# A change to a kernel

A Trainium2 kernel in raw Bass. Each change is traced through the code before it is run; then its result is given, and at the end why.

## The inputs

From the reference program:

~~~python
kernel_name = 'mk_macaron_d1_jaxref_r8_f661d2'
_drawn_inputs = setup_inputs
def setup_inputs(seed: int=0):
    np.random.seed(seed)
    _w = jnp.asarray
    def _L0_attn_setup():
        import jax, jax.numpy as jnp
        import numpy as np
        W_SEG = 256
        R = 4
        H = 16
        key = jax.random.key(seed)
        k0, k1, k2 = jax.random.split(key, 3)
        B, S, Hid = (2, 1024, 128)
        X = jax.random.normal(k0, (B, S, Hid), dtype=jnp.float32)
        Wq = jax.random.normal(k1, (Hid, Hid), dtype=jnp.float32) * 0.02
        bq = jnp.zeros((Hid,), jnp.float32)
        Wkv = jax.random.normal(k2, (Hid, 2 * Hid), dtype=jnp.float32) * 0.02
        bkv = jnp.zeros((2 * Hid,), jnp.float32)
        return {'X': X, 'Wq': Wq, 'bq': bq, 'Wkv': Wkv, 'bkv': bkv}
    _L0_attn_in = _L0_attn_setup()
    def _L0_ffn_setup():
        import jax, jax.numpy as jnp
        import numpy as np
        B, S, D, H, E = (4, 256, 128, 512, 8)
        key = jax.random.key(seed)
        ks = jax.random.split(key, 8)
        s_d = 1.0 / np.sqrt(D)
        s_h = 1.0 / np.sqrt(H)
        return {'x': jax.random.normal(ks[0], (B, S, D), dtype=jnp.float32), 'gate_w': jax.random.uniform(ks[1], (E, D), jnp.float32, -s_d, s_d), 'gate_b': jax.random.uniform(ks[2], (E,), jnp.float32, -s_d, s_d), 'w1': jax.random.uniform(ks[3], (E, H, D), jnp.float32, -s_d, s_d), 'b1': jax.random.uniform(ks[4], (E, H), jnp.float32, -s_d, s_d), 'w2': jax.random.uniform(ks[5], (E, D, H), jnp.float32, -s_h, s_h), 'b2': jax.random.uniform(ks[6], (E, D), jnp.float32, -s_h, s_h)}
    _L0_ffn_in = _L0_ffn_setup()
    _d = {'L0_attn_X': _L0_attn_in['X'], 'L0_attn_Wq': _L0_attn_in['Wq'], 'L0_attn_bq': _L0_attn_in['bq'], 'L0_attn_Wkv': _L0_attn_in['Wkv'], 'L0_attn_bkv': _L0_attn_in['bkv'], 'L0_ffn_gate_w': _L0_ffn_in['gate_w'], 'L0_ffn_gate_b': _L0_ffn_in['gate_b'], 'L0_ffn_w1': _L0_ffn_in['w1'], 'L0_ffn_b1': _L0_ffn_in['b1'], 'L0_ffn_w2': _L0_ffn_in['w2'], 'L0_ffn_b2': _L0_ffn_in['b2']}
    _x0 = _d['L0_attn_X']
    _d['L0_attn_X'] = jax.random.normal(jax.random.fold_in(jax.random.key(seed), 1), (32, 256, 128), dtype=_x0.dtype)
    del _x0
    return _d
def setup_inputs(seed=0):
    import zlib
    import numpy as np
    out = dict(_drawn_inputs(seed))
    spreads = {'L0_attn_bq': (0.0, 0.8), 'L0_attn_bkv': (0.0, 0.1)}
    factors = {'L0_attn_Wq': 8.0, 'L0_attn_Wkv': 2.919}
    for name, (base, spread) in spreads.items():
        noise = np.random.default_rng([zlib.crc32(name.encode()), seed]).standard_normal(out[name].shape)
        drawn = base * np.exp(spread * noise) if base else spread * noise
        out[name] = jnp.asarray(drawn.astype(out[name].dtype))
    for name, factor in factors.items():
        out[name] = (out[name] * factor).astype(out[name].dtype)
    return out
~~~

## The kernel

This version passes the check below.

~~~python
from contextlib import ExitStack
import numpy as np
import concourse.bass as bass
from concourse import mybir
ALU = mybir.AluOpType
ACT = mybir.ActivationFunctionType
AX = mybir.AxisListType
F32 = mybir.dt.float32
BF16 = mybir.dt.bfloat16
I32 = mybir.dt.int32
U32 = mybir.dt.uint32
P = 128
HEADS, HEAD_DIM, R = 16, 8, 4
CLASS_HEADS = HEADS // R
CLASS_CH = CLASS_HEADS * HEAD_DIM
ROWS = CLASS_HEADS // 2
C_IDENT, C_TRI, C_IOTA, C_LOWER, C_HEAD, C_END = 0, 128, 256, 264, 336, 340
def shape_constants(experts):
    c = np.zeros((P, C_END), np.float32)
    k = np.arange(P)
    c[:, C_IDENT:C_IDENT + P] = k[:, None] == k[None, :]
    c[:, C_TRI:C_TRI + P] = k[:, None] < k[None, :]
    e = np.arange(experts)
    c[:, C_IOTA:C_IOTA + experts] = e - experts
    c[:, C_LOWER:C_LOWER + (experts + 1) * experts] = (e[None, :] < np.arange(experts + 1)[:, None]).reshape(1, -1)
    c[:, C_HEAD:C_HEAD + CLASS_HEADS] = (k[:, None] % CLASS_CH) // HEAD_DIM == np.arange(CLASS_HEADS)[None, :]
    return c
def macaron_kernel(nc, x, w_qkv, b_qkv, gate_w, gate_b, w1, b1, w2, b2, consts, out):
    TOKENS, D = x.shape
    E = gate_w.shape[1]
    HID = w1.shape[2]
    HC = HID // P
    CHUNKS = TOKENS // (P * R)
    SMALL = CHUNKS * 3 // 8
    LARGE = CHUNKS - SMALL
    groups = {(0, 0): (0, SMALL, 0), (0, 1): (SMALL, LARGE, 1), (1, 0): (0, LARGE, 1), (1, 1): (LARGE, SMALL, 0)}
    phases = list(groups)
    norms = {("attn", 0): (0, SMALL), ("attn", 1): (SMALL, LARGE - SMALL), ("attn", 2): (LARGE, SMALL)}
    norms.update({("ffn",) + k: v[:2] for k, v in groups.items()})
    TG_MAX = LARGE * R
    QUAD = 4
    SEQ = P // 2
    AHEAD = 2
    MIN_TILES = [n * R for n in (SMALL, LARGE)]
    MAX_TILES = [n + E for n in MIN_TILES]
    LOADED_TILES = [-(-(n + AHEAD) // QUAD) * QUAD for n in MAX_TILES]
    ROWS_CAP = [n * P for n in LOADED_TILES]
    EPS = 1e-5
    FILLS, SPARES = 4, 2
    FILL = [n * D // P // FILLS for n in ROWS_CAP]
    SCALE = float(1.0 / np.sqrt(HEAD_DIM))
    QKV = 3 * CLASS_CH
    sorted_in = [nc.dram_tensor(f"sorted_in{b}", (ROWS_CAP[b], D), F32, kind="Internal").ap() for b in range(2)]
    sorted_out = [nc.dram_tensor(f"sorted_out{b}", (MAX_TILES[b] * P, D), F32, kind="Internal").ap() for b in range(2)]
    x_chunks = x.rearrange("(c p r) d -> p c (r d)", p=P, r=R)
    out_chunks = out.rearrange("(c p r) d -> p c (r d)", p=P, r=R)
    with ExitStack() as ctx:
        def sb(name, shape, dt=F32):
            return ctx.enter_context(nc.sbuf_tensor(name, shape, dt))
        def sem(name):
            return ctx.enter_context(nc.semaphore(name))
        bank = [ctx.enter_context(nc.psum_tensor(f"bank{i}", [P, 512], F32)) for i in range(8)]
        cst = sb("cst", [P, C_END])
        ident = cst[:, C_IDENT:C_IDENT + P]
        expert_iota = cst[:, C_IOTA:C_IOTA + E]
        lower = cst[:, C_LOWER:C_LOWER + (E + 1) * E].rearrange("p (i e) -> p i e", e=E)
        head_mask = cst[:, C_HEAD:C_HEAD + CLASS_HEADS]
        tri = sb("tri", [P, P], BF16)
        ones = sb("ones", [P, P], BF16)
        w1_sb = sb("w1_sb", [P, E, HID])
        w2_sb = sb("w2_sb", [P, E, HC, D])
        b1_sb = sb("b1_sb", [P, E * HC])
        b2_sb = sb("b2_sb", [P, E, D])
        gate_sb = sb("gate_sb", [P, E])
        gate_b_sb = sb("gate_b_sb", [P, E])
        wqkv_sb = sb("wqkv_sb", [P, R, QKV])
        bqkv_sb = sb("bqkv_sb", [P, R, QKV])
        x_sb = sb("x_sb", [P, CHUNKS, R * D])
        xn_sb = sb("xn_sb", [P, CHUNKS, R, D])
        stats = {kind: sb(f"stats_{kind}", [P, TG_MAX, 6]) for kind in ("attn", "ffn")}
        mean = sb("mean", [P, TG_MAX])
        var = sb("var", [P, TG_MAX])
        diff = sb("diff", [P, TG_MAX])
        m2 = sb("m2", [P, TG_MAX])
        std = sb("std", [P, TG_MAX])
        rstd = sb("rstd", [P, TG_MAX])
        xnT = sb("xnT", [P, 2, R, P])
        logits = sb("logits", [P, TG_MAX, E])
        top = sb("top", [P, TG_MAX])
        hit = sb("hit", [P, TG_MAX, E])
        first = sb("first", [P, TG_MAX])
        onehot = sb("onehot", [P, TG_MAX, E], BF16)
        place = sb("place", [P, TG_MAX, E])
        tiles_i = sb("tiles_i", [P, E], I32)
        tiles_f = sb("tiles_f", [P, E])
        starts_m = sb("starts_m", [P, E + 1, E])
        starts_f = sb("starts_f", [P, E + 1])
        starts = {k: sb(f"starts_{k[0]}{k[1]}", [P, E + 1], I32) for k in phases}
        first_row = sb("first_row", [P, E + 1])
        rows_f = sb("rows_f", [P, TG_MAX])
        rows = {k: sb(f"rows_{k[0]}{k[1]}", [P, groups[k][1] * R], U32) for k in phases}
        zeros = sb("zeros", [P, max(FILL)])
        tiles = sb("tiles", [P, max(LOADED_TILES), D])
        x_stage = sb("x_stage", [P, D])
        xT = sb("xT", [P, P])
        hT = sb("hT", [P, HC, P])
        V_SLOTS = 3
        NEXT_NORM = 1
        qk = sb("qk", [P, 2, R, CLASS_CH])
        q_by_class = sb("q_by_class", [P, R, P])
        k_by_head = sb("k_by_head", [P, CLASS_HEADS, P])
        v_pairs = sb("v_pairs", [P, V_SLOTS, R, ROWS, 2, 2 * (HEAD_DIM + 1)])
        row_max = sb("row_max", [P, R * CLASS_HEADS])
        probs = sb("probs", [P, 2, R, CLASS_HEADS * SEQ])
        probsT = sb("probsT", [P, R * ROWS, P])
        inv_sum = sb("inv_sum", [P, R * CLASS_HEADS])
        attended = sb("attended", [P, R * CLASS_HEADS, HEAD_DIM])
        consts_loaded, weights_loaded = sem("consts_loaded"), sem("weights_loaded")
        XL = 8
        x_loaded = [sem(f"x_loaded{i}") for i in range(XL)]
        experts_loaded = sem("experts_loaded")
        zeros_ready = sem("zeros_ready")
        padded = [sem(f"padded{b}") for b in range(2)]
        spares_filled = sem("spares_filled")
        v_done = sem("v_done")
        consts_ready = sem("consts_ready")
        var_ready, std_ready = sem("var_ready"), sem("std_ready")
        xn_ready = sem("xn_ready")
        xnT_done, xnT_copied = sem("xnT_done"), sem("xnT_copied")
        logits_done, onehot_ready, ranks_done = sem("logits_done"), sem("onehot_ready"), sem("ranks_done")
        routed = sem("routed")
        scattered = {k: sem(f"scattered_{k[0]}{k[1]}") for k in phases}
        tiles_loaded = {k: sem(f"tiles_loaded_{k[0]}{k[1]}") for k in phases}
        x_staged = {k: sem(f"x_staged_{k[0]}{k[1]}") for k in phases}
        xT_done = {k: sem(f"xT_done_{k[0]}{k[1]}") for k in phases}
        xT_copied = {k: sem(f"xT_copied_{k[0]}{k[1]}") for k in phases}
        h_done = {k: sem(f"h_done_{k[0]}{k[1]}") for k in phases}
        relu_v = {k: sem(f"relu_v_{k[0]}{k[1]}") for k in phases}
        relu_a = {k: sem(f"relu_a_{k[0]}{k[1]}") for k in phases}
        y_done = {k: sem(f"y_done_{k[0]}{k[1]}") for k in phases}
        y_copied = {k: sem(f"y_copied_{k[0]}{k[1]}") for k in phases}
        y_stored = {k: sem(f"y_stored_{k[0]}{k[1]}") for k in phases}
        experts_done, pe_phases = sem("experts_done"), sem("pe_phases")
        gathered = [sem(f"gathered{c}") for c in range(CHUNKS)]
        qkv_done, qk_ready, v_ready = sem("qkv_done"), sem("qk_ready"), sem("v_ready")
        qT_done, q_ready, kT_done, k_ready = sem("qT_done"), sem("q_ready"), sem("kT_done"), sem("k_ready")
        scores_done, shifted, exp_done = sem("scores_done"), sem("shifted"), sem("exp_done")
        probsT_done, probsT_copied = sem("probsT_done"), sem("probsT_copied")
        ctx_done, ctx_used = sem("ctx_done"), sem("ctx_used")
        x_final, out_stored = sem("x_final"), sem("out_stored")
        block = ctx.enter_context(nc.Block())
        norm_order = [("ffn", 0, 0), ("ffn", 0, 1), ("attn", 0), ("attn", 1), ("ffn", 1, 0), ("attn", 2), ("ffn", 1, 1)]
        norm_base = {step: sum(norms[s][1] for s in norm_order[:i]) for i, step in enumerate(norm_order)}
        norm_phase = {step: i for i, step in enumerate(norm_order)}
        route_phase = {k: i for i, k in enumerate(phases)}
        attention_runs = [(0, LARGE), (LARGE, SMALL)]
        attn_base = {0: norm_base["attn", 0], LARGE: norm_base["attn", 2]}
        def expert_bounds(eng, k):
            top = MAX_TILES[groups[k][2]]
            return [eng.value_load(starts[k][0:1, e:e + 1], min_val=e, max_val=top) for e in range(E + 1)]
        @block.sync
        def _(sp):
            per = CHUNKS // XL
            for i in range(XL):
                sp.dma_start(x_sb[:, i * per:(i + 1) * per, :],
                             x_chunks[:, i * per:(i + 1) * per, :]).then_inc(x_loaded[i], 16)
            def pad(b):
                fill = sorted_in[b].rearrange("(n p k) d -> n p (k d)", p=P, n=FILLS)
                for n in range(FILLS):
                    sp.dma_start(fill[n], zeros[:, 0:FILL[b]]).then_inc(padded[b], 16)
            sp.wait_ge(zeros_ready, 1)
            pad(0)
            sp.dma_start(w1_sb[:], w1).then_inc(experts_loaded, 16)
            sp.dma_start(b1_sb[:], b1).then_inc(experts_loaded, 16)
            sp.dma_start(w2_sb[:], w2).then_inc(experts_loaded, 16)
            sp.dma_start(b2_sb[:], b2.partition_broadcast(P)).then_inc(experts_loaded, 16)
            pad(1)
            for b in range(2):
                spare = sorted_out[b][MIN_TILES[b] * P:MAX_TILES[b] * P, :].rearrange("(p k) d -> p (k d)", p=P)
                for n in range(SPARES):
                    w = spare.shape[1] // SPARES
                    sp.dma_start(spare[:, n * w:(n + 1) * w], zeros[:, 0:w]).then_inc(spares_filled, 16)
            def expert_io(k):
                _, chunks, b = groups[k]
                quads_in = sorted_in[b].rearrange("(m q p) d -> m p q d", p=P, q=QUAD)
                tiles_out = sorted_out[b].rearrange("(n p) d -> n p d", p=P)
                sp.wait_ge(scattered[k], 16 * chunks * R)
                total = sp.value_load(starts[k][0:1, E:E + 1], min_val=E, max_val=MAX_TILES[b])
                if k[0] == 0:
                    sp.wait_ge(spares_filled, 16 * 2 * SPARES)
                sp.dma_start(tiles[:, 0:QUAD, :], quads_in[0]).then_inc(tiles_loaded[k], 16)
                with sp.Fori(1, (total + (AHEAD + QUAD - 1)) // QUAD) as m:
                    sp.wait_ge(tiles_loaded[k], 16 * m)
                    sp.dma_start(tiles[:, bass.ds(QUAD * m, QUAD), :],
                                 quads_in[bass.ds(m, 1)]).then_inc(tiles_loaded[k], 16)
                with sp.Fori(0, total) as i:
                    sp.wait_ge(y_copied[k], i + 2)
                    sp.dma_start(tiles_out[bass.ds(i, 1)], tiles[:, bass.ds(i, 1), :]).then_inc(y_stored[k], 16)
                sp.wait_ge(y_stored[k], 16 * total)
                sp.sem_inc(experts_done, 1)
            for k in phases:
                expert_io(k)
            for c in range(CHUNKS):
                sp.wait_ge(x_final, c + 1)
                sp.dma_start(out_chunks[:, c, :], x_sb[:, c, :]).then_inc(out_stored, 16)
            sp.wait_ge(out_stored, 16 * CHUNKS)
        @block.gpsimd
        def _(pool):
            def scatter(k):
                at, chunks, b = groups[k]
                pool.wait_ge(routed, route_phase[k] + 1)
                pool.wait_ge(padded[b], 16 * FILLS)
                for t in range(chunks * R):
                    pool.indirect_dma_start(
                        out=sorted_in[b], out_offset=bass.IndirectOffsetOnAxis(ap=rows[k][:, t:t + 1], axis=0),
                        in_=xn_sb[:, at + t // R, t % R, :], in_offset=None).then_inc(scattered[k], 16)
            def gather(k):
                at, chunks, b = groups[k]
                pool.wait_ge(spares_filled, 16 * 2 * SPARES)
                pool.wait_ge(experts_done, route_phase[k] + 1)
                for t in range(chunks * R):
                    pool.indirect_dma_start(
                        out=xn_sb[:, at + t // R, t % R, :], out_offset=None, in_=sorted_out[b],
                        in_offset=bass.IndirectOffsetOnAxis(ap=rows[k][:, t:t + 1], axis=0),
                    ).then_inc(gathered[at + t // R], 16)
            for f in range(2):
                for g in range(2):
                    scatter((f, g))
                for g in range(2):
                    gather((f, g))
        @block.scalar
        def _(act):
            act.dma_start(cst[:], consts).then_inc(consts_loaded, 16)
            act.dma_start(gate_sb[:], gate_w).then_inc(weights_loaded, 16)
            act.dma_start(gate_b_sb[:], gate_b.partition_broadcast(P)).then_inc(weights_loaded, 16)
            act.dma_start(wqkv_sb[:], w_qkv).then_inc(weights_loaded, 16)
            act.dma_start(bqkv_sb[:], b_qkv.partition_broadcast(P)).then_inc(weights_loaded, 16)
            def deviation(step):
                act.wait_ge(var_ready, norm_phase[step] + 1)
                n = norms[step][1] * R
                nc.scalar.activation(std[:, 0:n], var[:, 0:n], ACT.Sqrt).then_inc(std_ready, 1)
            def copy_xnT(n):
                act.wait_ge(xnT_done, n + 1)
                nc.scalar.activation(xnT[:, n % 2, :, :], bank[0][:, :], ACT.Copy).then_inc(xnT_copied, 1)
            def experts(k):
                act.wait_ge(experts_loaded, 64)
                act.wait_ge(routed, route_phase[k] + 1)
                bounds = expert_bounds(act, k)
                def copy_xT(i):
                    act.wait_ge(xT_done[k], i + 1)
                    nc.scalar.activation(xT[:], bank[6][:, 0:P], ACT.Copy).then_inc(xT_copied[k], 1)
                copy_xT(0)
                for e in range(E):
                    with act.Fori(bounds[e], bounds[e + 1]) as i:
                        for c in range(1, HC, 2):
                            act.wait_ge(h_done[k], HC * i + c + 1)
                            nc.scalar.activation(hT[:, c, :], bank[c][:, 0:P], ACT.Relu,
                                                 bias=b1_sb[:, e * HC + c:e * HC + c + 1]).then_inc(relu_a[k], 1)
                        copy_xT(i + 1)
            def attention(at, chunks):
                base = attn_base[at]
                def split_q(j):
                    act.wait_ge(qT_done, at + j + 1)
                    for r in range(R):
                        s = slice(r * CLASS_CH, (r + 1) * CLASS_CH)
                        last = nc.scalar.activation(q_by_class[s, r, :], bank[2][s, 0:P], ACT.Copy)
                    last.then_inc(q_ready, 1)
                def softmax_exp(j):
                    n = at + j
                    for s in range(2):
                        act.wait_ge(shifted, 2 * n + s + 1)
                        part = probs[:, n % 2, 2 * s:2 * s + 2, :]
                        nc.scalar.activation(part, part, ACT.Exp, scale=SCALE).then_inc(exp_done, 1)
                def copy_probsT(j):
                    n = at + j
                    for s in range(2):
                        act.wait_ge(probsT_done, 2 * n + s + 1)
                        nc.scalar.activation(probsT[:, 4 * s:4 * s + 4, :], bank[6 + s][:, :],
                                             ACT.Copy).then_inc(probsT_copied, 1)
                copy_xnT(base)
                split_q(0)
                copy_xnT(base + 1)
                softmax_exp(0)
                split_q(1)
                for j in range(chunks):
                    if at == 0 and j == NEXT_NORM:
                        deviation(("attn", 1))
                    if j + 2 < chunks:
                        copy_xnT(base + j + 2)
                    copy_probsT(j)
                    if j + 2 < chunks:
                        split_q(j + 2)
                    if j + 1 < chunks:
                        softmax_exp(j + 1)
            def gate(k):
                step = ("ffn",) + k
                for j in range(norms[step][1]):
                    copy_xnT(norm_base[step] + j)
            deviation(("ffn", 0, 0))
            gate((0, 0))
            deviation(("ffn", 0, 1))
            gate((0, 1))
            experts((0, 0))
            experts((0, 1))
            act.wait_ge(consts_ready, 1)
            deviation(("attn", 0))
            attention(*attention_runs[0])
            deviation(("ffn", 1, 0))
            gate((1, 0))
            deviation(("attn", 2))
            attention(*attention_runs[1])
            deviation(("ffn", 1, 1))
            gate((1, 1))
            experts((1, 0))
            experts((1, 1))
        @block.vector
        def _(dve):
            count = [0]
            def done(ins):
                count[0] += 1
                return ins.then_inc(v_done, 1)
            def own():
                dve.wait_ge(v_done, count[0])
            nc.vector.memset(zeros[:], 0.0).then_inc(zeros_ready, 1)
            dve.wait_ge(consts_loaded, 16)
            done(nc.vector.tensor_copy(tri[:], cst[:, C_TRI:C_TRI + P]))
            done(nc.vector.memset(ones[:], 1.0))
            done(nc.vector.memset(q_by_class[:], 0.0))
            done(nc.vector.memset(v_pairs[:], 0.0))
            own()
            for h in range(2):
                s = slice(h * SEQ, (h + 1) * SEQ)
                at = h * (HEAD_DIM + 1) + HEAD_DIM
                for slot in range(V_SLOTS):
                    for r in range(R):
                        done(nc.vector.memset(v_pairs[s, slot, r, :, :, at:at + 1], 1.0))
            own()
            nc.vector.tensor_copy(probs[:, 0, 0, 0:1], ones[:, 0:1]).then_inc(consts_ready, 1)
            dve.wait_ge(weights_loaded, 64)
            def moments(step, c):
                for r in range(R):
                    t = (c - norms[step][0]) * R + r
                    done(nc.vector.bn_stats(stats[step[0]][:, t, :], x_sb[:, c, r * D:(r + 1) * D]))
            def normalise(step):
                at, chunks = norms[step]
                t = slice(0, chunks * R)
                st = stats[step[0]]
                own()
                me, mo = st[:, t, 1], st[:, t, 4]
                done(nc.vector.tensor_tensor(mean[:, t], me, mo, ALU.add))
                done(nc.vector.tensor_tensor(diff[:, t], me, mo, ALU.subtract))
                done(nc.vector.tensor_tensor(m2[:, t], st[:, t, 2], st[:, t, 5], ALU.add))
                own()
                done(nc.vector.tensor_scalar(mean[:, t], mean[:, t], 0.5, None, ALU.mult))
                done(nc.vector.tensor_tensor(diff[:, t], diff[:, t], diff[:, t], ALU.mult))
                done(nc.vector.tensor_scalar(m2[:, t], m2[:, t], 1.0 / D, EPS, ALU.mult, ALU.add))
                own()
                nc.vector.scalar_tensor_tensor(out=var[:, t], in0=diff[:, t], scalar=0.25, in1=m2[:, t],
                                               op0=ALU.mult, op1=ALU.add).then_inc(var_ready, 1)
                dve.wait_ge(std_ready, norm_phase[step] + 1)
                done(nc.vector.reciprocal(rstd[:, t], std[:, t]))
                own()
                for j in range(chunks):
                    for r in range(R):
                        i = j * R + r
                        last = nc.vector.tensor_scalar(xn_sb[:, at + j, r, :], x_sb[:, at + j, r * D:(r + 1) * D],
                                                       mean[:, i:i + 1], rstd[:, i:i + 1],
                                                       ALU.subtract, ALU.mult)
                    last.then_inc(xn_ready, 1)
            def route(k):
                n = route_phase[k]
                tg = groups[k][1] * R
                t = slice(0, tg)
                def per_expert(ap):
                    return ap.unsqueeze(1).to_broadcast([P, tg, E])
                def per_token(ap):
                    return ap[:, t].unsqueeze(2).to_broadcast([P, tg, E])
                dve.wait_ge(logits_done, n + 1)
                done(nc.vector.tensor_tensor(logits[:, t], bank[2][:, 0:tg * E].rearrange("p (t e) -> p t e", e=E),
                                             per_expert(gate_b_sb[:]), ALU.add))
                own()
                done(nc.vector.tensor_reduce(top[:, t], logits[:, t], AX.X, ALU.max))
                own()
                done(nc.vector.tensor_tensor(hit[:, t], logits[:, t], per_token(top), ALU.is_ge))
                own()
                done(nc.vector.tensor_tensor(hit[:, t], hit[:, t], per_expert(expert_iota), ALU.mult))
                own()
                done(nc.vector.tensor_reduce(first[:, t], hit[:, t], AX.X, ALU.min))
                own()
                nc.vector.tensor_tensor(onehot[:, t], per_expert(expert_iota), per_token(first),
                                        ALU.is_equal).then_inc(onehot_ready, 1)
                dve.wait_ge(ranks_done, n + 1)
                ranks = bank[3][:, 0:(tg + 1) * E].rearrange("p (t e) -> p t e", e=E)
                done(nc.vector.tensor_scalar(tiles_i[:], ranks[:, tg, :], float(P - 1), None, ALU.add))
                own()
                done(nc.vector.tensor_scalar(tiles_i[:], tiles_i[:], P.bit_length() - 1, None,
                                             ALU.arith_shift_right))
                own()
                done(nc.vector.tensor_scalar(tiles_f[:], tiles_i[:], 1.0, None, ALU.max))
                own()
                done(nc.vector.tensor_tensor(starts_m[:], lower, tiles_f[:].unsqueeze(1).to_broadcast([P, E + 1, E]),
                                             ALU.mult))
                own()
                done(nc.vector.tensor_reduce(starts_f[:], starts_m[:], AX.X, ALU.add))
                own()
                done(nc.vector.tensor_copy(starts[k][:], starts_f[:]))
                done(nc.vector.tensor_scalar(first_row[:], starts_f[:], float(P), None, ALU.mult))
                own()
                done(nc.vector.tensor_tensor(place[:, t], ranks[:, 0:tg, :], per_expert(first_row[:, 0:E]), ALU.add))
                own()
                done(nc.vector.tensor_tensor(place[:, t], place[:, t], onehot[:, t], ALU.mult))
                own()
                done(nc.vector.tensor_reduce(rows_f[:, t], place[:, t], AX.X, ALU.add))
                own()
                nc.vector.tensor_copy(rows[k][:], rows_f[:, t]).then_inc(routed, 1)
            def experts(k):
                dve.wait_ge(experts_loaded, 64)
                dve.wait_ge(routed, route_phase[k] + 1)
                bounds = expert_bounds(dve, k)
                own()
                dve.sem_inc(y_copied[k], 1)
                def stage(i):
                    dve.wait_ge(tiles_loaded[k], 16 * (i // QUAD + 1))
                    nc.vector.tensor_copy(x_stage[:].unsqueeze(1), tiles[:, bass.ds(i, 1), :]).then_inc(x_staged[k], 1)
                stage(0)
                dve.wait_ge(xT_done[k], 1)
                stage(1)
                for e in range(E):
                    with dve.Fori(bounds[e], bounds[e + 1]) as i:
                        for n, c in enumerate(range(0, HC, 2)):
                            dve.wait_ge(h_done[k], HC * i + c + 1)
                            nc.vector.tensor_scalar(hT[:, c, :], bank[c][:, 0:P],
                                                    b1_sb[:, e * HC + c:e * HC + c + 1], 0.0,
                                                    ALU.add, ALU.max).then_inc(relu_v[k], 1)
                        dve.wait_ge(xT_done[k], i + 2)
                        stage(i + 2)
                        dve.wait_ge(y_done[k], i + 1)
                        nc.vector.tensor_tensor(tiles[:, bass.ds(i, 1), :], bank[4][:, 0:D].unsqueeze(1),
                                                b2_sb[:, e:e + 1, :], ALU.add).then_inc(y_copied[k], 1)
            def add_ffn(f, c):
                dve.wait_ge(gathered[c], 16 * R * (f + 1))
                return nc.vector.scalar_tensor_tensor(
                    out=x_sb[:, c, :], in0=xn_sb[:, c, :, :].rearrange("p r d -> p (r d)"), scalar=0.5,
                    in1=x_sb[:, c, :], op0=ALU.mult, op1=ALU.add)
            def prepare(step):
                at, chunks = norms[step]
                for c in range(at, at + chunks):
                    done(add_ffn(0, c))
                    own()
                    moments(step, c)
            def attention(at, chunks):
                ffn_step = ("ffn", 1, 0 if at == 0 else 1)
                def take_qkv(j):
                    n = at + j
                    dve.wait_ge(qkv_done, n + 1)
                    qkv = bank[1][:, 0:R * QKV].rearrange("p (r n) -> p r n", r=R)
                    nc.vector.tensor_tensor(qk[:].rearrange("p s r n -> p r s n"),
                                            qkv[:, :, 0:2 * CLASS_CH].rearrange("p r (s n) -> p r s n", s=2),
                                            bqkv_sb[:, :, 0:2 * CLASS_CH].rearrange("p r (s n) -> p r s n", s=2),
                                            ALU.add).then_inc(qk_ready, 1)
                    for b in range(2):
                        s = slice(b * SEQ, (b + 1) * SEQ)
                        for h in range(2):
                            col = h * (HEAD_DIM + 1)
                            def pair(ap):
                                return ap[s, :, 2 * CLASS_CH:].rearrange("p r (w h d) -> p r w h d", h=2,
                                                                         d=HEAD_DIM)[:, :, :, h, :]
                            last = nc.vector.tensor_tensor(
                                v_pairs[h * SEQ:(h + 1) * SEQ, n % V_SLOTS, :, :, b, col:col + HEAD_DIM],
                                pair(qkv), pair(bqkv_sb), ALU.add)
                    last.then_inc(v_ready, 1)
                def split_k(j):
                    n = at + j
                    dve.wait_ge(kT_done, n + 1)
                    nc.vector.tensor_tensor(k_by_head[:], bank[3][:, 0:P].unsqueeze(1).to_broadcast([P, CLASS_HEADS, P]),
                                            head_mask.unsqueeze(2).to_broadcast([P, CLASS_HEADS, P]),
                                            ALU.mult).then_inc(k_ready, 1)
                def shift(j):
                    n = at + j
                    for s in range(2):
                        dve.wait_ge(scores_done, 2 * n + s + 1)
                        sc = bank[4 + s][:, :].rearrange("p (h q) -> p h q", q=SEQ)
                        m = row_max[:, 8 * s:8 * s + 8]
                        done(nc.vector.tensor_reduce(m, sc, AX.X, ALU.max))
                        own()
                        nc.vector.tensor_tensor(
                            probs[:, n % 2, 2 * s:2 * s + 2, :].rearrange("p r (h q) -> p (r h) q", q=SEQ), sc,
                            m.unsqueeze(2).to_broadcast([P, 8, SEQ]), ALU.subtract).then_inc(shifted, 1)
                def attend(j):
                    n = at + j
                    dve.wait_ge(ctx_done, n + 1)
                    for b in range(2):
                        s = slice(b * SEQ, (b + 1) * SEQ)
                        got = bank[1][s, 0:R * ROWS * 4 * (HEAD_DIM + 1)].rearrange(
                            "p (w b h d) -> p w b h d", b=2, h=2, d=HEAD_DIM + 1)[:, :, b, :, :]
                        inv = inv_sum[s, :].rearrange("p (w h) -> p w h", h=2)
                        done(nc.vector.reciprocal(inv, got[:, :, :, HEAD_DIM]))
                        own()
                        last = nc.vector.tensor_tensor(
                            attended[s, :, :].rearrange("p (w h) d -> p w h d", h=2), got[:, :, :, 0:HEAD_DIM],
                            inv.unsqueeze(3).to_broadcast([SEQ, R * ROWS, 2, HEAD_DIM]), ALU.mult)
                    last.then_inc(ctx_used, 1)
                    dve.wait_ge(ctx_used, n + 1)
                    for r in range(R):
                        mine = x_sb[:, n, r * D:(r + 1) * D].rearrange("p (h s d) -> p h s d", s=R, d=HEAD_DIM)[:, :, r, :]
                        done(nc.vector.tensor_tensor(mine, mine, attended[:, r * CLASS_HEADS:(r + 1) * CLASS_HEADS, :],
                                                     ALU.add))
                    own()
                    moments(ffn_step, n)
                take_qkv(0)
                split_k(0)
                take_qkv(1)
                shift(0)
                split_k(1)
                for j in range(chunks):
                    if j + 2 < chunks:
                        take_qkv(j + 2)
                        split_k(j + 2)
                    if j + 1 < chunks:
                        shift(j + 1)
                    if at == 0 and j == NEXT_NORM - 1:
                        prepare(("attn", 1))
                        normalise(("attn", 1))
                    attend(j)
            for f, g in phases[:2]:
                at, chunks, _ = groups[f, g]
                for c in range(at, at + chunks):
                    dve.wait_ge(x_loaded[c * XL // CHUNKS], 16)
                    moments(("ffn", f, g), c)
                if g == 1:
                    route((0, 0))
                normalise(("ffn", f, g))
            route((0, 1))
            experts((0, 0))
            experts((0, 1))
            prepare(("attn", 0))
            normalise(("attn", 0))
            attention(*attention_runs[0])
            normalise(("ffn", 1, 0))
            prepare(("attn", 2))
            normalise(("attn", 2))
            route((1, 0))
            attention(*attention_runs[1])
            normalise(("ffn", 1, 1))
            route((1, 1))
            experts((1, 0))
            experts((1, 1))
            for c in range(CHUNKS):
                add_ffn(1, c).then_inc(x_final, 1)
        @block.tensor
        def _(pe):
            def transpose_xn(n, c):
                pe.wait_ge(xn_ready, n + 1)
                if n >= 1:
                    pe.wait_ge(xnT_copied, n)
                for r in range(R):
                    last = nc.tensor.transpose(bank[0][:, r * P:(r + 1) * P], xn_sb[:, c, r, :], ident)
                last.then_inc(xnT_done, 1)
            def gate(k):
                at, chunks, _ = groups[k]
                base = norm_base[("ffn",) + k]
                for j in range(chunks + 1):
                    if j < chunks:
                        transpose_xn(base + j, at + j)
                    if j >= 1:
                        pe.wait_ge(xnT_copied, base + j)
                        for r in range(R):
                            t = (j - 1) * R + r
                            last = nc.tensor.matmul(bank[2][:, t * E:(t + 1) * E], xnT[:, (base + j - 1) % 2, r, :],
                                                    gate_sb[:], start=True, stop=True)
                last.then_inc(logits_done, 1)
            def rank(k):
                tg = groups[k][1] * R
                pe.wait_ge(onehot_ready, route_phase[k] + 1)
                nc.tensor.matmul(bank[3][:, 0:tg * E], tri[:], onehot[:, 0:tg].rearrange("p t e -> p (t e)"),
                                 start=True, stop=False, skip_group_check=True)
                for t in range(tg):
                    last = nc.tensor.matmul(bank[3][:, (t + 1) * E:(tg + 1) * E].rearrange("p (t e) -> p t e", e=E),
                                            ones[:], onehot[:, t:t + 1, :].to_broadcast([P, tg - t, E]),
                                            start=False, stop=(t == tg - 1), skip_group_check=True)
                last.then_inc(ranks_done, 1)
            def experts(k):
                pe.wait_ge(experts_loaded, 64)
                pe.wait_ge(routed, 2 * k[0] + 2)
                bounds = expert_bounds(pe, k)
                def transpose_x(i):
                    pe.wait_ge(x_staged[k], i + 1)
                    nc.tensor.transpose(bank[6][:, 0:P], x_stage[:], ident).then_inc(xT_done[k], 1)
                transpose_x(0)
                for e in range(E):
                    with pe.Fori(bounds[e], bounds[e + 1]) as i:
                        pe.wait_ge(xT_copied[k], i + 1)
                        for c in range(HC):
                            nc.tensor.matmul(bank[c][:, 0:P], w1_sb[:, e, c * P:(c + 1) * P], xT[:],
                                             start=True, stop=True).then_inc(h_done[k], 1)
                        transpose_x(i + 1)
                        pe.wait_ge(y_copied[k], i + 1)
                        for c in range(HC):
                            pe.wait_ge(relu_a[k] if c % 2 else relu_v[k], HC // 2 * i + c // 2 + 1)
                            last = nc.tensor.matmul(bank[4][:, 0:D], hT[:, c, :], w2_sb[:, e, c, :],
                                                    start=(c == 0), stop=(c == HC - 1))
                        last.then_inc(y_done[k], 1)
                pe.wait_ge(xT_copied[k], bounds[E] + 1)
                pe.sem_inc(pe_phases, 1)
            def attention(at, chunks):
                base = attn_base[at]
                def project(j):
                    n = base + j
                    m = at + j
                    pe.wait_ge(xnT_copied, n + 1)
                    if m >= 1:
                        pe.wait_ge(v_ready, m)
                    if j >= 3:
                        pe.wait_ge(ctx_used, m - 2)
                    for r in range(R):
                        last = nc.tensor.matmul(bank[1][:, r * QKV:(r + 1) * QKV], xnT[:, n % 2, r, :],
                                                wqkv_sb[:, r, :], start=True, stop=True)
                    last.then_inc(qkv_done, 1)
                def transpose_qk(j):
                    pe.wait_ge(qk_ready, at + j + 1)
                    for s, done in ((0, qT_done), (1, kT_done)):
                        nc.tensor.transpose(bank[2 + s][:, 0:P], qk[:, s, :, :].rearrange("p r n -> p (r n)"),
                                            ident).then_inc(done, 1)
                def scores(j):
                    n = at + j
                    pe.wait_ge(q_ready, n + 1)
                    pe.wait_ge(k_ready, n + 1)
                    for r in range(R):
                        if n >= 1 and r % 2 == 0:
                            pe.wait_ge(shifted, 2 * n - 1 + r // 2)
                        for b in range(2):
                            s = slice(b * SEQ, (b + 1) * SEQ)
                            last = nc.tensor.matmul(bank[4 + r // 2][s, (r % 2) * 256:(r % 2) * 256 + 256],
                                                    q_by_class[:, r, s], k_by_head[:, :, s], start=True, stop=True)
                        if r % 2:
                            last.then_inc(scores_done, 1)
                def transpose_probs(j):
                    n = at + j
                    for s in range(2):
                        pe.wait_ge(exp_done, 2 * n + s + 1)
                        for u in range(4):
                            r, w = 2 * s + u // 2, u % 2
                            last = nc.tensor.transpose(bank[6 + s][:, u * P:(u + 1) * P],
                                                       probs[:, n % 2, r, w * P:(w + 1) * P], ident)
                        last.then_inc(probsT_done, 1)
                def weigh_values(j):
                    n = at + j
                    pe.wait_ge(v_ready, min(n + 3, at + chunks))
                    if j >= chunks - 2:
                        pe.wait_ge(ctx_used, n)
                    for s in range(2):
                        pe.wait_ge(probsT_copied, 2 * n + s + 1)
                        for u in range(4):
                            r, w = 2 * s + u // 2, u % 2
                            wide = 4 * (HEAD_DIM + 1)
                            last = nc.tensor.matmul(bank[1][:, (4 * s + u) * wide:(4 * s + u + 1) * wide],
                                                    probsT[:, 4 * s + u, :],
                                                    v_pairs[:, n % V_SLOTS, r, w, :, :].rearrange("p b n -> p (b n)"),
                                                    start=True, stop=True)
                    last.then_inc(ctx_done, 1)
                transpose_xn(base, at)
                project(0)
                transpose_qk(0)
                transpose_xn(base + 1, at + 1)
                scores(0)
                project(1)
                transpose_qk(1)
                for j in range(chunks):
                    if j + 2 < chunks:
                        transpose_xn(base + j + 2, at + j + 2)
                    if j + 1 < chunks:
                        scores(j + 1)
                    if j + 2 < chunks:
                        project(j + 2)
                    transpose_probs(j)
                    if j + 2 < chunks:
                        transpose_qk(j + 2)
                    weigh_values(j)
                pe.wait_ge(ctx_used, at + chunks)
            pe.wait_ge(consts_loaded, 16)
            pe.wait_ge(weights_loaded, 64)
            gate((0, 0))
            rank((0, 0))
            gate((0, 1))
            rank((0, 1))
            experts((0, 0))
            experts((0, 1))
            pe.wait_ge(consts_ready, 1)
            attention(*attention_runs[0])
            gate((1, 0))
            rank((1, 0))
            attention(*attention_runs[1])
            gate((1, 1))
            rank((1, 1))
            experts((1, 0))
            experts((1, 1))
def kernel(L0_attn_X, L0_attn_Wq, L0_attn_bq, L0_attn_Wkv, L0_attn_bkv, L0_ffn_gate_w, L0_ffn_gate_b,
           L0_ffn_w1, L0_ffn_b1, L0_ffn_w2, L0_ffn_b2):
    import concourse.bacc as bacc
    from concourse.bass_utils import run_bass_kernel_spmd
    shape = np.shape(L0_attn_X)
    d = shape[-1]
    e, hid, _ = np.shape(L0_ffn_w1)
    def by_class(w, parts):
        w = np.asarray(w).reshape(-1, parts, CLASS_HEADS, R, HEAD_DIM)
        return w.transpose(0, 3, 1, 2, 4).reshape(-1, R, parts * CLASS_CH)
    arrays = {
        "x": np.asarray(L0_attn_X).reshape(-1, d),
        "w_qkv": np.concatenate([by_class(L0_attn_Wq, 1), by_class(L0_attn_Wkv, 2)], axis=2),
        "b_qkv": np.concatenate([by_class(L0_attn_bq, 1), by_class(L0_attn_bkv, 2)], axis=2)[0],
        "gate_w": np.asarray(L0_ffn_gate_w).T,
        "gate_b": np.asarray(L0_ffn_gate_b),
        "w1": np.asarray(L0_ffn_w1).transpose(2, 0, 1),
        "b1": np.asarray(L0_ffn_b1).reshape(e * hid // P, P).T,
        "w2": np.asarray(L0_ffn_w2).reshape(e, d, hid // P, P).transpose(3, 0, 2, 1),
        "b2": np.asarray(L0_ffn_b2),
        "consts": shape_constants(e),
    }
    nc = bacc.Bacc("TRN2", target_bir_lowering=False, num_devices=1)
    maps, args = {}, []
    for name, a in arrays.items():
        a = np.ascontiguousarray(a)
        maps[f"in_{name}"] = a
        args.append(nc.dram_tensor(f"in_{name}", a.shape, mybir.dt.from_np(a.dtype), kind="ExternalInput").ap())
    args.append(nc.dram_tensor("out_x", arrays["x"].shape, F32, kind="ExternalOutput").ap())
    macaron_kernel(nc, *args)
    got = run_bass_kernel_spmd(nc, [maps], core_ids=[0])
    return got.results[0]["out_x"].reshape(shape)
~~~

## The check

Each version is built for the chip and then run in the instruction-level simulator with its race detector on. The run must end, and the outputs must be finite and agree with the reference within bounds. A version can fail by a data race, a semaphore race, a deadlock, NaN or inf, wrong values, a read of memory that it has not written, or a refusal by the build. The simulator fills memory that was never written with NaN and refuses most reads of bytes that still belong to an earlier tile.

## Change 1, to the kernel above

~~~diff
--- before.py
+++ after.py
@@ -100,7 +100,7 @@
         rows_f = sb("rows_f", [P, TG_MAX])
         rows = {k: sb(f"rows_{k[0]}{k[1]}", [P, groups[k][1] * R], U32) for k in phases}
         zeros = sb("zeros", [P, max(FILL)])
-        tiles = sb("tiles", [P, max(LOADED_TILES), D])
+        tiles = [sb(f"tiles{b}", [P, LOADED_TILES[b], D]) for b in range(2)]
         x_stage = sb("x_stage", [P, D])
         xT = sb("xT", [P, P])
         hT = sb("hT", [P, HC, P])
@@ -180,26 +180,30 @@
                 for n in range(SPARES):
                     w = spare.shape[1] // SPARES
                     sp.dma_start(spare[:, n * w:(n + 1) * w], zeros[:, 0:w]).then_inc(spares_filled, 16)
-            def expert_io(k):
+            def expert_total(k):
+                return sp.value_load(starts[k][0:1, E:E + 1], min_val=E, max_val=MAX_TILES[groups[k][2]])
+            def load_tiles(k):
                 _, chunks, b = groups[k]
                 quads_in = sorted_in[b].rearrange("(m q p) d -> m p q d", p=P, q=QUAD)
-                tiles_out = sorted_out[b].rearrange("(n p) d -> n p d", p=P)
                 sp.wait_ge(scattered[k], 16 * chunks * R)
-                total = sp.value_load(starts[k][0:1, E:E + 1], min_val=E, max_val=MAX_TILES[b])
-                if k[0] == 0:
-                    sp.wait_ge(spares_filled, 16 * 2 * SPARES)
-                sp.dma_start(tiles[:, 0:QUAD, :], quads_in[0]).then_inc(tiles_loaded[k], 16)
+                total = expert_total(k)
+                sp.dma_start(tiles[b][:, 0:QUAD, :], quads_in[0]).then_inc(tiles_loaded[k], 16)
                 with sp.Fori(1, (total + (AHEAD + QUAD - 1)) // QUAD) as m:
                     sp.wait_ge(tiles_loaded[k], 16 * m)
-                    sp.dma_start(tiles[:, bass.ds(QUAD * m, QUAD), :],
+                    sp.dma_start(tiles[b][:, bass.ds(QUAD * m, QUAD), :],
                                  quads_in[bass.ds(m, 1)]).then_inc(tiles_loaded[k], 16)
-                with sp.Fori(0, total) as i:
+            def store_tiles(k):
+                b = groups[k][2]
+                tiles_out = sorted_out[b].rearrange("(n p) d -> n p d", p=P)
+                with sp.Fori(0, expert_total(k)) as i:
                     sp.wait_ge(y_copied[k], i + 2)
-                    sp.dma_start(tiles_out[bass.ds(i, 1)], tiles[:, bass.ds(i, 1), :]).then_inc(y_stored[k], 16)
-                sp.wait_ge(y_stored[k], 16 * total)
-                sp.sem_inc(experts_done, 1)
-            for k in phases:
-                expert_io(k)
+                    sp.dma_start(tiles_out[bass.ds(i, 1)], tiles[b][:, bass.ds(i, 1), :]).then_inc(y_stored[k], 16)
+            sp.wait_ge(spares_filled, 16 * 2 * SPARES)
+            for f in range(2):
+                for g in range(2):
+                    load_tiles((f, g))
+                for g in range(2):
+                    store_tiles((f, g))
             for c in range(CHUNKS):
                 sp.wait_ge(x_final, c + 1)
                 sp.dma_start(out_chunks[:, c, :], x_sb[:, c, :]).then_inc(out_stored, 16)
@@ -217,7 +221,8 @@
             def gather(k):
                 at, chunks, b = groups[k]
                 pool.wait_ge(spares_filled, 16 * 2 * SPARES)
-                pool.wait_ge(experts_done, route_phase[k] + 1)
+                pool.wait_ge(y_stored[k], 16 * pool.value_load(starts[k][0:1, E:E + 1], min_val=E, max_val=MAX_TILES[b]))
+                pool.sem_inc(experts_done, 1)
                 for t in range(chunks * R):
                     pool.indirect_dma_start(
                         out=xn_sb[:, at + t // R, t % R, :], out_offset=None, in_=sorted_out[b],
@@ -252,7 +257,7 @@
                 copy_xT(0)
                 for e in range(E):
                     with act.Fori(bounds[e], bounds[e + 1]) as i:
-                        for c in range(1, HC, 2):
+                        for c in range(0, HC, 2):
                             act.wait_ge(h_done[k], HC * i + c + 1)
                             nc.scalar.activation(hT[:, c, :], bank[c][:, 0:P], ACT.Relu,
                                                  bias=b1_sb[:, e * HC + c:e * HC + c + 1]).then_inc(relu_a[k], 1)
@@ -419,15 +424,16 @@
                 bounds = expert_bounds(dve, k)
                 own()
                 dve.sem_inc(y_copied[k], 1)
+                tiles_b = tiles[groups[k][2]]
                 def stage(i):
                     dve.wait_ge(tiles_loaded[k], 16 * (i // QUAD + 1))
-                    nc.vector.tensor_copy(x_stage[:].unsqueeze(1), tiles[:, bass.ds(i, 1), :]).then_inc(x_staged[k], 1)
+                    nc.vector.tensor_copy(x_stage[:].unsqueeze(1), tiles_b[:, bass.ds(i, 1), :]).then_inc(x_staged[k], 1)
                 stage(0)
                 dve.wait_ge(xT_done[k], 1)
                 stage(1)
                 for e in range(E):
                     with dve.Fori(bounds[e], bounds[e + 1]) as i:
-                        for n, c in enumerate(range(0, HC, 2)):
+                        for c in range(1, HC, 2):
                             dve.wait_ge(h_done[k], HC * i + c + 1)
                             nc.vector.tensor_scalar(hT[:, c, :], bank[c][:, 0:P],
                                                     b1_sb[:, e * HC + c:e * HC + c + 1], 0.0,
@@ -435,7 +441,7 @@
                         dve.wait_ge(xT_done[k], i + 2)
                         stage(i + 2)
                         dve.wait_ge(y_done[k], i + 1)
-                        nc.vector.tensor_tensor(tiles[:, bass.ds(i, 1), :], bank[4][:, 0:D].unsqueeze(1),
+                        nc.vector.tensor_tensor(tiles_b[:, bass.ds(i, 1), :], bank[4][:, 0:D].unsqueeze(1),
                                                 b2_sb[:, e:e + 1, :], ALU.add).then_inc(y_copied[k], 1)
             def add_ffn(f, c):
                 dve.wait_ge(gathered[c], 16 * R * (f + 1))
@@ -595,10 +601,11 @@
                                              start=True, stop=True).then_inc(h_done[k], 1)
                         transpose_x(i + 1)
                         pe.wait_ge(y_copied[k], i + 1)
-                        for c in range(HC):
-                            pe.wait_ge(relu_a[k] if c % 2 else relu_v[k], HC // 2 * i + c // 2 + 1)
+                        order = list(range(0, HC, 2)) + list(range(1, HC, 2))
+                        for c in order:
+                            pe.wait_ge(relu_v[k] if c % 2 else relu_a[k], HC // 2 * i + c // 2 + 1)
                             last = nc.tensor.matmul(bank[4][:, 0:D], hT[:, c, :], w2_sb[:, e, c, :],
-                                                    start=(c == 0), stop=(c == HC - 1))
+                                                    start=(c == order[0]), stop=(c == order[-1]))
                         last.then_inc(y_done[k], 1)
                 pe.wait_ge(xT_copied[k], bounds[E] + 1)
                 pe.sem_inc(pe_phases, 1)
~~~

### Trace

1. The hunks, in diff order.
 - `tiles` becomes two SBUF tensors of `LOADED_TILES[b]` tiles.
 - SP's `expert_io` splits into `load_tiles` and `store_tiles`. Both loads of a half now precede both stores. The `spares_filled` wait moves to the front, and the `y_stored` wait and the `experts_done` increment leave SP.
 - Pool's `gather` takes the `y_stored` wait, with a `value_load` of `starts[k]`, and increments `experts_done`.
 - ACT's relu takes c = 0, 2 (banks 0, 2).
 - DVE uses `tiles_b` and takes c = 1, 3 (banks 1, 3).
 - PE's second matmul runs c in the order 0, 2, 1, 3, with the relu semaphores swapped.

2. Sizes. TOKENS = 8192, CHUNKS = 16, SMALL = 6, LARGE = 10, E = 8, HC = 4. MAX_TILES = [32, 48] and LOADED_TILES = [36, 52]. `tiles` was 26624 bytes per partition and is now 88·512 = 45056. The other large items are `x_sb` and `xn_sb` at 65536 together, w1 and w2 at 32768, `probs` at 8192, `zeros` at 6656, and `b2_sb`, `xnT` and `probsT` at 4096 each. With all the small tensors the sum is about 196840 bytes. The Trainium skill's SBUF page gives about 208 KiB usable on trn2, which is 212992. It fits with about 16 KB over.

3. Load bounds. The loop issues quads 1 up to (total+5)//4 − 1. For b = 0, total = 32 gives 9 quads, or 36 tiles. For b = 1, total = 48 gives 13 quads, or 52 tiles. DVE's last `stage` reads tile total+1, in quad (total+1)//4, which is exactly the last quad loaded. Nothing unloaded is read, and DVE's last wait covers every load.

4. Does loading both groups before storing deadlock? `load_tiles((0, 1))` needs `scattered`, which needs `routed` at 2. DVE runs `route((0, 1))` before `experts((0, 0))`, so no store is needed. In the second half, `load_tiles((1, 1))` needs `routed` at 4, and `route((1, 1))` precedes `experts((1, 0))` on DVE. The gates on PE and ACT likewise precede their experts. Pool issues both scatters before its gathers. Pool's first gather needs `y_stored[(0, 0)]`, which SP reaches once both loads are issued. No cycle.

5. Could the second half's load overwrite `tiles[1]` while stores of (0,1) still read it, now that SP has no `y_stored` wait? Groups (0,1) and (1,0) both have b = 1. SP waits for `scattered[k]` of (1,0). Pool issues that scatter only after `gather((0, 1))`, which passed `pool.wait_ge(y_stored[k], 16 * ...)`. All the stores have therefore landed. Groups (0,0) and (1,1) share `tiles[0]` and follow through `gather((0, 0))`. The same wait protects `sorted_in` from the next scatter, because every load precedes the group's last `y_copied`.

6. Pool's new wait asks for the whole count, 16·total, so no partial arrival can satisfy it. Its `value_load` reads `starts[k]`, which DVE wrote and waited on before `routed`. Pool waited for `routed` in `scatter`. `experts_done` has no waiter left. `gather` overwrites `xn_sb` chunks whose scatters finished before SP loaded them.

7. Stores: DVE's `sem_inc` makes `y_copied` 1 and tile 0 makes it 2, so `i + 2` covers tile i. Spares are waited on by SP before any load or store, as by Pool. The fills come earlier in SP's program, so that wait needs no later work.

8. Relu halves. For tile i, `h_done` reaches 4i+1 to 4i+4. ACT waits for 4i+1 and 4i+3; DVE waits for 4i+2 and 4i+4. On PE, c = 0 and 2 wait `relu_a` at 2i+1 and 2i+2, while c = 1 and 3 wait `relu_v` at 2i+1 and 2i+2. At i = 0 these are 1, 2, 1, 2, and at i = 20 they are 41, 42, 41, 42. `start` falls on c = 0 and `stop` on c = 3, the first and last issued. The bias column still follows c.

9. ACT's last `h_done` wait is now 4i+3, so may `copy_xT(i+1)` overwrite `xT` while the c = 3 matmul reads it? `copy_xT` waits `xT_done` at i+2, raised by the transpose issued after that matmul. The TensorE page says matmuls start and complete in program order. Closed. Banks 0 to 3 are rewritten only after PE has waited for all four relus, so no bank has a reader and a writer at once.

10. Group change: SP's old wait also held DVE back between (0,0) and (0,1). Now `tiles_loaded[(0, 1)]` may already be full when DVE arrives.
 - Bank 4: can PE's first `y` matmul of (0,1) meet the last `y` read of (0,0)? The bare `sem_inc` of `y_copied` alone proves no completion. PE must first see `x_staged[(0, 1)]`, raised by a DVE copy queued after that read. The PSUM page calls VectorE's queue strict FIFO, and many signals here already hang on the last of several DVE instructions.
 - Bank 6 and `xT`: PE waits `xT_copied` at `bounds[E] + 1` before leaving the group.
 - `x_stage`: PE's last transpose was waited on before `stage(total + 1)`, so no reader remains.

11. One pair remains at this group change: `stage(total + 1)` of (0,0) and `stage(0)` of (0,1) both write `x_stage`, with the last `tensor_tensor` between them. `own()` covers only `v_done`, whose count is old by then, so no semaphore separates the writes. Both are on DVE's FIFO queue, and the first value is read by nobody. The hazard the Vector page measures is a read after a write; it does not give a write after a write as one. PE's transpose waits `x_staged[(0, 1)]` from the second write. The final contents are right unless the detector demands a semaphore even between ordered writes of one engine.

12. Weighing: space, counts, buffer reuse and accumulation all close. The riskiest new access is the early `stage(0)` of (0,1) into `x_stage`, held by DVE's queue order and by its own semaphore towards PE. A pass is expected, with a reported race on that pair as the main alternative.

Verdict before the run: it passes the check (chance of passing: 70 in 100).

### Result

The version failed with a data race.

~~~text
RaceCondition: Single-core race (core 0)
WRITE(x_stage) without proper synchronization with prior op WRITE(x_stage) which is DVE instruction #321, but this WRITE is only synchronized with DVE instructions through #320.
Prior Instruction I-3250 : DVE TensorCopy out=[dt.float32@x_stage_set:[[128, 128], [1, 128]]] in=[dt.float32@tiles0_set:R[DVE_tmp_3255][[4608, 128], [1, 128]]]  update:S[x_staged_00]++1
Current Instruction I-3355 : DVE TensorCopy wait:S[tiles_loaded_01]>=16 out=[dt.float32@x_stage_set:[[128, 128], [1, 128]]] in=[dt.float32@tiles1_set:[[6656, 128], [1, 128]]]  update:S[x_staged_01]++1
~~~

## Trying a fix

Step 11 names this pair. I-3250, DVE #321, is `stage(total + 1)` of (0,0), signalling `x_staged_00`; I-3355 is `stage(0)` of (0,1), synchronised through #320. DVE must wait for its group's last `y_copied[k]`, `bounds[E] + 1`, which also covers the preceding stage copy.

~~~diff
--- before.py
+++ after.py
@@ -444,4 +444,5 @@
                         nc.vector.tensor_tensor(tiles_b[:, bass.ds(i, 1), :], bank[4][:, 0:D].unsqueeze(1),
                                                 b2_sb[:, e:e + 1, :], ALU.add).then_inc(y_copied[k], 1)
+                dve.wait_ge(y_copied[k], bounds[E] + 1)
             def add_ffn(f, c):
                 dve.wait_ge(gathered[c], 16 * R * (f + 1))
~~~

One bare increment and one per tile bring `y_copied[k]` to `bounds[E] + 1`, all from DVE instructions before the wait, so it cannot deadlock. It orders both `x_stage` writes and finishes the bank 4 read before the next group's signals. PE and ACT already meet through `xT_copied`, the relu semaphores and `h_done`. The main risk is a later race in the second half, where reuse now rests on Pool's `y_stored` wait; that chain appears complete. Chance of passing: 88 in 100.

The patched version passed the check.

The passing run confirms the cause and the added wait. The patched version was not run on a chip. The patch cures the fault: the `x_stage` copy and the bias add must complete before the next group's `stage(0)`. A narrower mend would be `dve.wait_ge(x_staged[k], bounds[E] + 2)`. The wait also runs after (0,1) and (1,1), where this pair does not need it. Both loads still precede both stores.

## Why change 1 failed

The check requires a wait to prove the earlier DVE write complete; the message shows that queue order does not count. In the passing kernel SP waited for `16 * total` on `y_stored` before loading the next group, and each store waited on `y_copied`, so `tiles_loaded` for (0,1) carried the order.

Harm on a chip is unclear. The Trainium skill's VectorE page measures stale reads after writes, removed by one intervening op; here a `tensor_tensor` intervenes between two writes.

The trace in hindsight. Step 11 found the exact pair and wrote that "no semaphore separates the writes", then let "Both are on DVE's FIFO queue" stand as the likely answer. It assumed that the detector accepts issue order between writes of one engine.

The kernel's own style pointed the other way: `own()` follows nearly every dependent DVE step. It even separates `done(nc.vector.memset(v_pairs[:], 0.0))` from the later memsets of 1.0 into the same tensor, a write after a write on DVE.

Step 10 observed that "SP's old wait also held DVE back between (0,0) and (0,1)". For `x_stage` it tested only the last reader, never whether that removed wait had also ordered the two writers.

Step 12 then counted buffer reuse among the things that "all close". It named the early `stage(0)` as the riskiest access but took it to be "held by DVE's queue order", which this check does not accept as proof. The space total in step 2 recounts to 196840 bytes, and the relu and load counts hold. The patched version changes none of these.

To carry over. When a change removes or moves a wait, list what it also ordered indirectly. For each pair of accesses to the same bytes across it, at least one a write, look for a remaining chain of completion waits, or an explicit drain, from the earlier access to the later one, even when both are on VectorE. This checker does not accept VectorE queue order as that proof.
